# A change to a kernel

A Trainium2 kernel in raw Bass for eight cores. Each change is traced through the code before it is run; then its result is given, and at the end why.

## The inputs

From the reference program:

~~~python
kernel_name = 'mk_macaron_d1_jaxref_2048_62271c'
def setup_inputs(seed: int = 0):
    np.random.seed(seed)
    _w = jnp.asarray
    def _L0_attn_setup():
        import jax, jax.numpy as jnp
        import numpy as np
        B, T, D, H = (2, 2048, 2048, 16)
        HS = D // H
        key = jax.random.key(seed)
        ks = jax.random.split(key, 5)
        s = 0.02
        return {'x': jax.random.normal(ks[0], (B, T, D), dtype=jnp.float32), 'wq': jax.random.normal(ks[1], (D, D), dtype=jnp.float32) * s, 'wk': jax.random.normal(ks[2], (D, D), dtype=jnp.float32) * s, 'wv': jax.random.normal(ks[3], (D, D), dtype=jnp.float32) * s, 'wo': jax.random.normal(ks[4], (D, D), dtype=jnp.float32) * s}
    _L0_attn_in = _L0_attn_setup()
    def _L0_ffn_setup():
        import jax, jax.numpy as jnp
        import numpy as np
        Q_MAX = 127.0
        def _ste_round(x):
            return x + jax.lax.stop_gradient(jnp.round(x) - x)
        key = jax.random.key(seed)
        k1, k2 = jax.random.split(key)
        B, S, D_IN, D_OUT = (4, 4096, 2048, 2048)
        x = jax.random.normal(k1, (B, S, D_IN), dtype=jnp.float32)
        weight = jax.random.normal(k2, (D_OUT, D_IN), dtype=jnp.float32) / np.sqrt(D_IN)
        return {'x': x, 'weight': weight}
    _L0_ffn_in = _L0_ffn_setup()
    _d = {
        "L0_attn_x": _L0_attn_in["x"],
        "L0_attn_wq": _L0_attn_in["wq"],
        "L0_attn_wk": _L0_attn_in["wk"],
        "L0_attn_wv": _L0_attn_in["wv"],
        "L0_attn_wo": _L0_attn_in["wo"],
        "L0_ffn_weight": _L0_ffn_in["weight"],
    }
    _x0 = _d["L0_attn_x"]
    _d["L0_attn_x"] = jax.random.normal(jax.random.fold_in(jax.random.key(seed), 1), (4, 4096, 2048), dtype=_x0.dtype)
    del _x0
    return _d
~~~

## The kernel

This version passes the check below. Parts that the changes do not touch are left out, as marked.

~~~python
import numpy as np
import concourse.bass as bass
import concourse.mybir as mybir
from concourse.bass_utils import run_bass_kernel_spmd
from contextlib import ExitStack
F32 = mybir.dt.float32
BF16 = mybir.dt.bfloat16
I32 = mybir.dt.int32
AF = mybir.ActivationFunctionType
ALU = mybir.AluOpType
AX = mybir.AxisListType
D = 2048
T = 4096
NT = 32
NIC = 16
H = 16
NHG = H // 2
OWN = 16
EPS = 1e-5
SH = 256.5
WMEAN_INV = 1.0 / (D * D)
def own_tiles(j):
    return [t for t in range(NT) if (0 if (t % 4) in (0, 3) else 1) == j]
MAGIC = 12582912.0
UNITS = [u for t5 in range(8) for u in
         [("k", 0, t5), ("k", 1, t5)] + ([("q", 0, t5), ("q", 1, t5)] if t5 < 4 else [])
         + [("v", tc, t5) for tc in range(4)]]
NU = len(UNITS)
UIDX = {u: n for n, u in enumerate(UNITS)}
NORMED = [n for n, u in enumerate(UNITS) if u[0] != "v"]
NN = len(NORMED)
STEPS = [(qg, dc, side, k) for qg in range(4) for dc in range(2) for side in range(2) for k in range(4 * qg + 4)]
NS = len(STEPS)
FIRST = [s for s in range(NS) if s == 0 or STEPS[s][:2] != STEPS[s - 1][:2]]
NG = len(FIRST)
MASKS = [sum(STEPS[r][3] >= 4 * STEPS[r][0] for r in range(s)) for s in range(NS + 1)]
O_END = [4 * (t + 1) + 4 * max(0, t - 2) for t in range(OWN)]
F_END = [4 * min(t + 3, OWN) + 4 * (t + 1) for t in range(OWN)]
def unit_ends():
    ends, n = [], 0
    for u in range(NU):
        n += 8 if UNITS[u][0] == "v" else 16
        ends.append(n)
        n += u - 2 in NORMED
    return ends, n
UNIT_END, N_FILL = unit_ends()
GROUP_FILL = 8
def filled(s):
    g = sum(f <= s for f in FIRST)
    return GROUP_FILL * g + (N_FILL - GROUP_FILL * NG) * (s + 1) // NS
DONE_AT = [min(s for s in range(NS) if filled(s) >= UNIT_END[u]) for u in range(NU)]
def build():
    nc = bass.Bass("TRN2", target_bir_lowering=False)
    x0 = nc.dram_tensor("x0", [T, D], F32, kind="ExternalInput").ap()
    wqT = nc.dram_tensor("wqT", [D, D], F32, kind="ExternalInput").ap()
    wkT = nc.dram_tensor("wkT", [D, D], F32, kind="ExternalInput").ap()
    wvT = nc.dram_tensor("wvT", [D, D], F32, kind="ExternalInput").ap()
    woT = nc.dram_tensor("woT", [D, D], F32, kind="ExternalInput").ap()
    wfT = nc.dram_tensor("wfT", [D, D], F32, kind="ExternalInput").ap()
    ident_in = nc.dram_tensor("ident_in", [128, 128], F32, kind="ExternalInput").ap()
    maskd_in = nc.dram_tensor("maskd_in", [128, 128], F32, kind="ExternalInput").ap()
    msel_in = nc.dram_tensor("msel_in", [128, OWN], F32, kind="ExternalInput").ap()
    schs_in = nc.dram_tensor("schs_in", [128, 1], F32, kind="ExternalInput").ap()
    y_out = nc.dram_tensor("y_out", [OWN, 128, D], F32, kind="ExternalOutput").ap()
    s_y1own = nc.dram_tensor("s_y1own", [OWN, 128, D], F32, kind="Internal").ap()
    s_ylT = nc.dram_tensor("s_ylT", [NT, 128, NIC * 128], BF16, kind="Internal").ap()
    s_attn = nc.dram_tensor("s_attn", [OWN, 128, D], BF16, kind="Internal").ap()
    s_wq = nc.dram_tensor("s_wq", [NIC, 128, D], BF16, kind="Internal").ap()
    with ExitStack() as ctx:
        def sem(name):
            return ctx.enter_context(nc.semaphore(name))
        def sb(name, shape, dt=F32):
            return ctx.enter_context(nc.sbuf_tensor(name, shape, dt))
        def vec(name):
            return sb(name, [128, 1])
        l_const = sem("l_const")
        l_st = [sem(f"l_st{i}") for i in range(NIC)]
        l_x = [sem(f"l_x{i}") for i in range(5)]
        l_tr = [sem("l_tr0"), sem("l_tr1")]
        l_trx = [sem("l_trx0"), sem("l_trx1")]
        l_ylT = [sem("l_ylT0"), sem("l_ylT1")]
        l_y1st = [sem("l_y1st0"), sem("l_y1st1")]
        l_wqst = sem("l_wqst")
        l_str = [sem(f"l_str{i}") for i in range(3)]
        l_w = [sem("l_w0"), sem("l_w1")]
        l_atst = [sem(f"l_atst{i}") for i in range(4)]
        l_wo = sem("l_wo")
        l_wq = sem("l_wq")
        l_at = [sem("l_at0"), sem("l_at1")]
        l_y = [sem(f"l_y{i}") for i in range(5)]
        l_tr2 = [sem("l_tr2_0"), sem("l_tr2_1")]
        l_out = [sem(f"l_out{i}") for i in range(5)]
        c_v = sem("c_v")
        v_init = sem("v_init")
        v_wabs = sem("v_wabs")
        v_wsum = sem("v_wsum")
        v_wq = sem("v_wq")
        v_mean = sem("v_mean")
        v_r = sem("v_r")
        v_y1 = sem("v_y1")
        v_var2 = sem("v_var2")
        v_nb = sem("v_nb")
# ... lines 103 to 126 left out
        p_wsum = sem("p_wsum")
        p_ffn = sem("p_ffn")
        p_u = sem("p_u")
        p_nrm = sem("p_nrm")
# ... lines 131 to 160 left out
        def at(name, kb, shape, dt=F32):
            return nc.alloc_sbuf_tensor_at(name, shape, dt, offset=a0 + int(kb * 1024))
        wq = at("wq", 0, [128, NIC, D], BF16)
        stage = [at(f"stage{i}", 8 + 8 * i, [128, D]) for i in range(NIC)]
        xbuf = [at(f"xbuf{i}", 64 + 8 * i, [128, D]) for i in range(5)]
        xfirst = [at(f"xfirst{i}", 164 + 8 * i, [128, D]) for i in range(3)]
        y1b = [at(f"y1b{i}", 104 + 8 * i, [128, D]) for i in range(2)]
        y1ln = [at(f"y1ln{i}", 120 + 4 * i, [128, D], BF16) for i in range(2)]
        ylnT = [at(f"ylnT{i}", 128 + 4 * i, [128, NIC, 128], BF16) for i in range(2)]
        xmA = at("xmA", 136, [128, D])
        xqb = [at(f"xqb{i}", 144 + 4 * i, [128, D], BF16) for i in range(2)]
        xqTb = [at(f"xqTb{i}", kb, [128, NIC, 128], BF16) for i, kb in enumerate((152, 156, 192))]
        sqA = at("sqA", 160, [128, D], BF16)
        absA = at("absA", 188, [128, D], BF16)
        def x_of(t):
            return xfirst[t] if t < 3 else xbuf[t % 5]
        def xqT_of(t):
            return xqTb[2] if t == 2 else xqTb[t % 2]
        Kt = [at(f"Kt{i}", 97 * i, [128, 2, T], BF16) for i in range(2)]
        Vh = [at(f"Vh{i}", 97 * i + 16, [128, NT, 2, 129], BF16) for i in range(2)]
# ... lines 181 to 194 left out
        ps = ctx.enter_context(nc.psum_tensor("ps", [128, 4096], F32))
        def bank(i, n=512):
            return ps[:, i * 512:i * 512 + n]
        Sps = [bank(0), bank(1), bank(2)]
        obank = ps[:, 3 * 512:5 * 512].rearrange("p (b f) -> p b f", b=2)[:, :, 0:258].rearrange(
            "p b (l f) -> p b l f", l=2)
        nbank = bank(5)
        pbank = [bank(6), bank(7)]
        blk = ctx.enter_context(nc.Block())
        @blk.sync
        def _(y):
            def load_x(t):
                if t == 3:
                    y.wait_ge(v_wq, 12)
                if t >= 8:
                    y.wait_ge(v_y1, 4 * (t - 5) + 4)
                y.dma_start(x_of(t)[:, :], x0[t * 128:(t + 1) * 128, :]).then_inc(l_x[t % 5], 16)
            def trans_x(t):
                y.wait_ge(a_xq, t + 1)
                if t >= 3:
                    y.wait_ge(p_ffn, 4 * max(t - 2, 1) + 4)
                y.dma_start_transpose(out=xqT_of(t)[:, :, :], in_=xqb[t % 2][:, :]).then_inc(l_trx[t % 2], 16)
            def trans_y(t):
                b = t % 2
                y.wait_ge(a_yln, t + 1)
                if t >= 2:
                    y.wait_ge(l_ylT[b], 16 * (t // 2))
                y.dma_start_transpose(out=ylnT[b][:, :, :], in_=y1ln[b][:, :]).then_inc(l_tr[b], 16)
            def load_stream(m):
                t5 = m % 8
                if m < 8:
                    y.wait_ge(l_ylT[0], 16 * (2 * t5 + 2))
                    y.wait_ge(l_ylT[1], 16 * (2 * t5 + 2))
                if m == 1:
                    y.wait_ge(p_ffn, 4 * NT)
                    y.wait_ge(v_y1, 4 * NT)
                    y.wait_ge(l_wqst, 128)
                if m >= 3:
                    y.wait_ge(p_u, NU * ((m - 3) // 8) + UIDX[("v", 3, (m - 3) % 8)] + 1)
                y.dma_start(ylstr[m % 3].ap().rearrange("p q c n -> p q (c n)"),
                            s_ylT[4 * t5:4 * t5 + 4, :, :].rearrange("q p f -> p q f")).then_inc(l_str[m % 3], 16)
            for n in range(NIC):
                y.dma_start(stage[n][:, :], wfT[n * 128:(n + 1) * 128, :]).then_inc(l_st[n], 16)
                if n in (1, 4, 7):
                    load_x(n // 3)
            for t in range(3):
                trans_x(t)
            load_x(3)
            load_x(4)
            for t in range(2, NT):
                if t + 3 < NT:
                    load_x(t + 3)
                if t + 1 < NT:
                    trans_x(t + 1)
                if t == 2:
                    trans_y(0)
                trans_y(t - 1)
                if t >= 17 and t < 25:
                    c = slice((t - 17) * 2, (t - 17) * 2 + 2)
                    if t == 17:
                        y.wait_ge(v_wq, NIC)
                    y.dma_start(s_wq[c, :, :].rearrange("c p f -> p c f"), wq[:, c, :]).then_inc(l_wqst, 16)
                if t == 26:
                    load_stream(0)
            load_stream(1)
            trans_y(NT - 1)
            def store_attn(hg, qg):
                y.wait_ge(v_att, NG * hg + 2 * qg + 2)
                y.dma_start(s_attn[4 * qg:4 * qg + 4, :, hg * 256:(hg + 1) * 256].rearrange("t p d -> p t d"),
                            attn_sb[:, 4 * qg:4 * qg + 4, :]).then_inc(l_atst[qg], 16)
            def load_at(t):
                y.wait_ge(l_atst[t // 4], 16 * NHG)
                if t == 1:
                    for qg in range(4):
                        y.wait_ge(l_atst[qg], 16 * NHG)
                    y.wait_ge(p_pv, NS * NHG)
                if t >= 2:
                    y.wait_ge(p_c, O_END[t - 2])
                y.dma_start_transpose(out=atb[t % 2][:, :, :], in_=s_attn[t, :, :]).then_inc(l_at[t % 2], 16)
            def load_y(t):
                if t == 2:
                    y.wait_ge(p_pv, NS * NHG)
                if t >= 5:
                    y.wait_ge(l_out[t % 5], 16 * (t // 5))
                y.dma_start(ybuf[t % 5][:, :], s_y1own[t, :, :]).then_inc(l_y[t % 5], 16)
            def trans_xq(t):
                y.wait_ge(a_xq3, t + 1)
                if t >= 2:
                    y.wait_ge(p_c, F_END[t - 2])
                y.dma_start_transpose(out=xq2T[t % 2][:, :, :], in_=xq2b[t % 2][:, :]).then_inc(l_tr2[t % 2], 16)
            def store_out(t):
                y.wait_ge(v_c, F_END[t])
                y.dma_start(y_out[t, :, :], ybuf[t % 5][:, :]).then_inc(l_out[t % 5], 16)
            for m in range(2, 11):
                load_stream(m)
            for hg in range(NHG):
                m0 = 8 * (hg + 1)
                store_attn(hg, 0)
                if hg < NHG - 1:
                    load_stream(m0 + 3)
                    store_attn(hg, 1)
                    load_stream(m0 + 4)
                    load_stream(m0 + 5)
                    store_attn(hg, 2)
                    for m in range(m0 + 6, m0 + 11):
                        if m < 8 * NHG:
                            load_stream(m)
                    store_attn(hg, 3)
                if hg == NHG - 2:
                    y.wait_ge(p_u, NU * NHG)
                    y.wait_ge(p_nrm, NN * NHG)
                    for half in range(2):
                        y.dma_start(wq2[half][:, :, :], s_wq[half * 8:half * 8 + 8, :, :].rearrange("c p f -> p c f")
                                    ).then_inc(l_wq, 16)
                    y.wait_ge(l_y1st[0], 16 * (OWN // 2))
                    y.wait_ge(l_y1st[1], 16 * (OWN // 2))
                    load_y(0)
                    load_y(1)
            store_attn(NHG - 1, 1)
            load_at(0)
            store_attn(NHG - 1, 2)
            store_attn(NHG - 1, 3)
            load_y(2)
            load_at(1)
            for t in range(OWN):
                if t >= 1 and t + 2 < OWN:
                    load_y(t + 2)
                if t + 2 < OWN:
# ... lines 323 to 331 left out
        def _(g):
# ... lines 333 to 335 left out
            g.dma_start(st_schs[:, :], schs_in[:, :]).then_inc(l_const, 16)
            g.wait_ge(v_y1, 12)
            for hg in range(NHG):
                st = hg % 2
                if hg == 1:
                    g.wait_ge(p_ffn, 4 * NT)
                    g.wait_ge(v_y1, 4 * NT)
                    g.wait_ge(l_wqst, 128)
                if hg >= 2:
                    g.wait_ge(p_u, NU * (hg - 1))
                c0 = hg * 256
                for n, src in (("k", wkT), ("v", wvT), ("q", wqT)):
                    g.dma_start(wsl[st][n][:, :, :], src.rearrange("(c p) o -> p c o", p=128)[:, :, c0:c0 + 256]
                                ).then_inc(l_w[st], 16)
            g.wait_ge(p_u, NU * NHG)
            g.wait_ge(p_pv, NS * (NHG - 1))
            g.dma_start(u2[:, :, :], woT.rearrange("(c p) o -> p c o", p=128)).then_inc(l_wo, 16)
        @blk.tensor
        def _(e):
            e.wait_ge(l_const, 64)
            def ffn_chunk(t, oc):
                n = 4 * t + oc
                if oc == 0:
                    e.wait_ge(l_trx[t % 2], 16 * (t // 2 + 1))
                if n >= 8:
                    e.wait_ge(v_y1, n - 7)
                for ic in range(NIC):
                    mm = e.matmul(bank(n % 8), xqT_of(t)[:, ic, :], wq[:, ic, oc * 512:(oc + 1) * 512],
                                  start=(ic == 0), stop=(ic == NIC - 1))
                mm.then_inc(p_ffn, 1)
            e.wait_ge(v_init, 5)
            e.wait_ge(v_wsum, 1)
            e.matmul(bank(5, 1), ones_f[:, :], st_mx[:, :], start=True, stop=True).then_inc(p_wsum, 1)
            e.wait_ge(l_trx[0], 16)
            e.wait_ge(l_trx[1], 16)
            for ic in range(NIC):
                e.wait_ge(v_wq, ic + 1)
                for n in range(8):
                    mm = e.matmul(bank(n), xqT_of(n // 4)[:, ic, :], wq[:, ic, n % 4 * 512:(n % 4 + 1) * 512],
                                  start=(ic == 0), stop=(ic == NIC - 1))
                    if ic == NIC - 1:
                        mm.then_inc(p_ffn, 1)
            for t in range(2, NT):
                for oc in range(4):
                    ffn_chunk(t, oc)
            def projections(hg):
                st = hg % 2
                e.wait_ge(l_w[st], 48 * (hg // 2 + 1))
                for u, (kind, j, t5) in enumerate(UNITS):
                    n = NU * hg + u
                    m = 8 * hg + t5
                    if kind == "k" and j == 0:
                        e.wait_ge(l_str[m % 3], 16 * (m // 3 + 1))
                    if n >= 2:
                        e.wait_ge(v_ev, n - 1)
                    else:
                        e.wait_ge(v_y1, 4 * NT - 1 + n)
                    for ic in range(NIC):
                        if kind == "v":
                            mm = e.matmul(pbank[n % 2][:, 0:256], ylstr[m % 3][:, j, ic, :], wsl[st]["v"][:, ic, :],
                                          start=(ic == 0), stop=(ic == NIC - 1))
                        else:
                            mm = e.matmul(pbank[n % 2], wsl[st][kind][:, ic, j * 128:(j + 1) * 128],
                                          ylstr[m % 3][:, :, ic, :], start=(ic == 0), stop=(ic == NIC - 1))
                        if ic == NIC - 1:
                            mm.then_inc(p_u, 1)
                        if kind != "v" or ic % 2 == 1:
                            yield
                    if u - 2 in NORMED:
                        q = NN * hg + NORMED.index(u - 2)
                        e.wait_ge(a_nsq, q + 1)
                        if q == 0:
                            e.wait_ge(v_y1, 4 * NT)
                        else:
                            e.wait_ge(v_nmax, q)
                        e.matmul(nbank, ones_b[:, :], chsc[q % 2][:, :], start=True, stop=True).then_inc(p_nrm, 1)
                        yield
            def scores(g):
                hg, s = g // NS, g % NS
                qg, dc, side, k = STEPS[s]
                off = max(0, k - 4 * qg) * 128
                kcol = (16 * side + k) * 128
                e.wait_ge(v_ev, NU * hg + 1 + max(UIDX[("q", dc, qg)], UIDX[("k", dc, 4 * side + k // 4)]))
                if g >= 3:
                    e.wait_ge(a_exp, g - 2)
                e.matmul(Sps[g % 3][:, off:512], Kt[hg % 2][:, dc, kcol:kcol + 128],
                         Qt[hg % 2][:, dc, qg * 512 + off:qg * 512 + 512], start=True, stop=True).then_inc(p_s, 1)
            def values(g):
# ... lines 424 to 430 left out
                if k >= 4 * qg:
                    e.wait_ge(v_mask, MASKS[NS] * hg + MASKS[s] + 1)
                for li in range(max(0, k - 4 * qg), 4):
                    mm = e.matmul(obank[:, li // 2, li % 2, :], Pt[g % 4][:, li * 128:(li + 1) * 128],
                                  Vh[hg % 2][:, kt, dc, :], start=(s in FIRST and li % 2 == 0),
                                  stop=(side == 1 and k == 4 * qg + li), skip_group_check=True)
                mm.then_inc(p_pv, 1)
            for _ in projections(0):
# ... lines 439 to 441 left out
            for hg in range(NHG):
                fill = projections(hg + 1) if hg + 1 < NHG else iter(())
                for s in range(NS):
                    g = NS * hg + s
                    if g + 2 < NS * NHG:
                        scores(g + 2)
                    n_fill = filled(s) - (filled(s - 1) if s else 0)
                    for _ in range(n_fill - n_fill // 2):
                        next(fill, None)
# ... lines 451 to 458 left out
            def o_tile(t):
                nonlocal n_c
                e.wait_ge(l_at[t % 2], 16 * (t // 2 + 1))
                if t == 0:
                    e.wait_ge(l_wo, 16)
                for oc in range(4):
                    if n_c >= 8:
                        e.wait_ge(v_c, n_c - 7)
                    for ic in range(NIC):
                        mm = e.matmul(bank(n_c % 8), atb[t % 2][:, ic, :], u2[:, ic, oc * 512:(oc + 1) * 512],
                                      start=(ic == 0), stop=(ic == NIC - 1))
                    mm.then_inc(p_c, 1)
                    n_c += 1
            def f_tile(t):
                nonlocal n_c
                e.wait_ge(l_tr2[t % 2], 16 * (t // 2 + 1))
                if t == 0:
                    e.wait_ge(l_wq, 32)
                for oc in range(4):
                    if n_c >= 8:
                        e.wait_ge(v_c, n_c - 7)
                    for ic in range(NIC):
                        mm = e.matmul(bank(n_c % 8), xq2T[t % 2][:, ic, :],
                                      wq2[ic // 8][:, ic % 8, oc * 512:(oc + 1) * 512],
                                      start=(ic == 0), stop=(ic == NIC - 1))
                    mm.then_inc(p_c, 1)
# ... lines 485 to 493 left out
        def _(a):
            a.wait_ge(v_init, 5)
            def xm_of(t):
                a.wait_ge(v_mean, t + 1)
                if t >= 1:
                    a.wait_ge(a_xq, t)
                a.activation(out=negm[:, :], in_=mv[:, 0:1], func=AF.Copy, scale=-1.0).then_inc(a_negm, 1)
                a.wait_ge(a_negm, t + 1)
                a.activation(out=xmA[:, :], in_=x_of(t)[:, :], func=AF.Identity,
                             bias=negm[:, 0:1]).then_inc(a_xm, 1)
            def sig_of(t):
                if t >= 1:
                    a.wait_ge(v_r, t)
                a.activation(out=sig1[:, :], in_=mv[:, 1:2], func=AF.Sqrt, bias=st_eps[:, 0:1]).then_inc(a_sig, 1)
            def xq_of(t):
                a.wait_ge(v_r, t + 1)
                if t >= 2:
                    a.wait_ge(l_trx[t % 2], 16 * (t // 2))
                a.activation(out=xqb[t % 2][:, :], in_=xmA[:, :], func=AF.Copy, bias=-MAGIC).then_inc(a_xq, 1)
            def square_of(t):
                a.wait_ge(v_y1, 4 * t + 4)
                if t >= 1:
                    a.wait_ge(a_sq, t)
                a.activation(out=sqA[:, :], in_=y1b[t % 2][:, :], func=AF.Square,
                             accum_out=sq2[t % 2][:, :]).then_inc(a_sq, 1)
            def sig2_of(t):
                a.wait_ge(v_var2, t + 1)
                a.activation(out=sig2[:, :], in_=var2[:, :], func=AF.Sqrt, bias=st_eps[:, 0:1]).then_inc(a_sig2, 1)
            def yln_of(t):
                b = t % 2
                a.wait_ge(v_nb, t + 1)
                if t >= 2:
                    a.wait_ge(l_tr[b], 16 * (t // 2))
                a.activation(out=y1ln[b][:, :], in_=y1b[b][:, :], func=AF.Identity, scale=inv2[b][:, 0:1],
                             bias=nb2[b][:, 0:1]).then_inc(a_yln, 1)
            def store_y1(t):
                a.wait_ge(v_y1, 4 * t + 4)
                a.dma_start(s_y1own[t, :, :], y1b[t % 2][:, :]).then_inc(l_y1st[t % 2], 16)
            def store_ylT(t):
                a.wait_ge(l_tr[t % 2], 16 * (t // 2 + 1))
                a.dma_start(s_ylT[t, :, :], ylnT[t % 2].ap().rearrange("p c n -> p (c n)")).then_inc(l_ylT[t % 2], 16)
            for n in range(0, NIC, 2):
                a.wait_ge(l_st[n], 16)
                if n >= 2:
                    a.wait_ge(a_wabs, n // 2)
                a.activation(out=absA[:, :], in_=stage[n][:, :], func=AF.Abs,
                             accum_out=wabs[:, n:n + 1]).then_inc(a_wabs, 1)
                if n in (4, 8, 12):
                    a.wait_ge(l_x[n // 4 - 1], 16)
                    xm_of(n // 4 - 1)
                    sig_of(n // 4 - 1)
                if n in (6, 10, 14):
                    xq_of(n // 4 - 1)
            a.wait_ge(v_wsum, 2)
            for c in range(NIC):
                a.activation(out=stage[c][:, :], in_=stage[c][:, :], func=AF.Copy,
                             scale=wsc_inv[:, 0:1]).then_inc(a_z, 1)
            xm_of(3)
            sig_of(3)
            square_of(0)
            xq_of(3)
            sig2_of(0)
            yln_of(0)
            store_y1(0)
            for t in range(2, NT):
                square_of(t - 1)
                if t - 1 < OWN:
                    store_y1(t - 1)
                if t + 2 < NT:
                    xm_of(t + 2)
                    sig_of(t + 2)
                sig2_of(t - 1)
                yln_of(t - 1)
                if t + 2 < NT:
                    xq_of(t + 2)
                store_ylT(t - 2)
            square_of(NT - 1)
            sig2_of(NT - 1)
            yln_of(NT - 1)
            store_ylT(NT - 2)
            store_ylT(NT - 1)
            def square_norm(hg, i):
                u = NORMED[i]
                kind, j, t5 = UNITS[u]
                q = NN * hg + i
                a.wait_ge(v_ev, NU * hg + u + 1)
                if q >= 2:
                    a.wait_ge(p_nrm, q - 1)
                src = (Kt if kind == "k" else Qt)[hg % 2]
                a.activation(out=chsc[q % 2][:, :], in_=src[:, j, t5 * 512:(t5 + 1) * 512],
                             func=AF.Square).then_inc(a_nsq, 1)
            a.wait_ge(a_sq, NT)
            def exp_bias(hg):
                a.wait_ge(v_nprod, hg + 1)
                a.activation(out=root[:, :], in_=nprod[:, :], func=AF.Sqrt).then_inc(a_root, 1)
                a.wait_ge(a_root, hg + 1)
                a.activation(out=negc[hg % 2][:, :], in_=root[:, :], func=AF.Copy, scale=-1.0).then_inc(a_negc, 1)
            for i in range(NN):
                square_norm(0, i)
            exp_bias(0)
            a.wait_ge(l_tr[0], 16 * (NT // 2))
            a.wait_ge(l_tr[1], 16 * (NT // 2))
            for hg in range(NHG):
                i = 0
                a.wait_ge(a_negc, hg + 1)
                for s, (qg, dc, side, k) in enumerate(STEPS):
                    g = NS * hg + s
                    off = max(0, k - 4 * qg) * 128
                    a.wait_ge(p_s, g + 1)
                    if g >= 4:
                        a.wait_ge(p_pv, g - 3)
                    a.activation(out=Pt[g % 4][:, off:512], in_=Sps[g % 3][:, off:512], func=AF.Exp,
                                 bias=negc[hg % 2][:, dc:dc + 1]).then_inc(a_exp, 1)
                    while hg + 1 < NHG and i < NN and (DONE_AT[NORMED[i]] + 3 <= s or s == NS - 1):
                        square_norm(hg + 1, i)
                        i += 1
                    if hg + 1 < NHG and s == min(NS - 1, DONE_AT[NORMED[-1] + 2] + 3):
                        exp_bias(hg + 1)
            a.wait_ge(p_pv, NS * NHG)
# ... lines 613 to 628 left out
        def _(v):
            n_c = 0
            def seq(ins):
                nonlocal n_c
                n_c += 1
                ins.then_inc(c_v, 1)
                v.wait_ge(c_v, n_c)
# ... lines 636 to 641 left out
            def stats_of(t):
                x = x_of(t)
                v.wait_ge(l_x[t % 5], 16 * (t // 5 + 1))
                for q in range(4):
                    ins = v.bn_stats(bn6[:, q, :], x[:, q * 512:(q + 1) * 512])
                seq(ins)
                if t >= 1:
                    v.wait_ge(a_sig, t)
                v.bn_aggr(mv[:, :], bn6.ap().rearrange("p a b -> p (a b)")).then_inc(v_mean, 1)
            def absmax_of(t):
                v.wait_ge(a_xm, t + 1)
                seq(v.reduce_max(st_am[:, :], xmA[:, :], axis=AX.X, apply_absolute_value=True))
                v.wait_ge(a_sig, t + 1)
                seq(v.reciprocal(st_inv[:, :], sig1[:, :]))
                seq(v.tensor_scalar(out=st_a[:, :], in0=sig1[:, :], scalar1=1e-8, scalar2=st_am[:, 0:1],
                                    op0=ALU.mult, op1=ALU.max))
                seq(v.tensor_scalar(out=st_ra[:, :], in0=st_a[:, :], scalar1=1.0 / 127.0, scalar2=None,
                                    op0=ALU.mult))
                seq(v.reciprocal(st_g[:, :], st_ra[:, :]))
            def round_of(t):
                v.tensor_scalar(out=xmA[:, :], in0=xmA[:, :], scalar1=st_g[:, 0:1], scalar2=MAGIC,
                                op0=ALU.mult, op1=ALU.add).then_inc(v_r, 1)
            def scale_of(t):
                seq(v.scalar_tensor_tensor(out=st_stb[t % 4][:, :], in0=st_a[:, :], scalar=st_inv[:, 0:1],
                                           in1=wscB[:, :], op0=ALU.mult, op1=ALU.mult))
            def y1_of(t, oc):
                b = t % 2
                v.wait_ge(p_ffn, 4 * t + oc + 1)
                if oc == 0 and t >= 2:
                    if t - 2 < OWN:
                        v.wait_ge(l_y1st[b], 16 * (t // 2))
                    v.wait_ge(a_yln, t - 1)
                c = slice(oc * 512, (oc + 1) * 512)
                v.scalar_tensor_tensor(out=y1b[b][:, c], in0=bank((4 * t + oc) % 8), scalar=st_stb[t % 4][:, 0:1],
                                       in1=x_of(t)[:, c], op0=ALU.mult, op1=ALU.add,
                                       accum_out=sum4[b][:, oc:oc + 1]).then_inc(v_y1, 1)
            def mean2_of(t):
                b = t % 2
                v.wait_ge(v_y1, 4 * t + 4)
                if t >= 2:
                    v.wait_ge(a_yln, t - 1)
                seq(v.reduce_sum(cs2[b][:, :], sum4[b][:, :], axis=AX.X))
                seq(v.tensor_scalar(out=st_msq[:, :], in0=cs2[b][:, :], scalar1=cs2[b][:, 0:1],
                                    scalar2=1.0 / (D * D), op0=ALU.mult, op1=ALU.mult))
            def var2_of(t):
                v.wait_ge(a_sq, t + 1)
                v.scalar_tensor_tensor(out=var2[:, :], in0=sq2[t % 2][:, :], scalar=1.0 / D, in1=st_msq[:, :],
                                       op0=ALU.mult, op1=ALU.subtract).then_inc(v_var2, 1)
            def scale2_of(t):
                b = t % 2
                v.wait_ge(a_sig2, t + 1)
                seq(v.reciprocal(inv2[b][:, :], sig2[:, :]))
                v.tensor_scalar(out=nb2[b][:, :], in0=cs2[b][:, :], scalar1=inv2[b][:, 0:1], scalar2=-1.0 / D,
                                op0=ALU.mult, op1=ALU.mult).then_inc(v_nb, 1)
# ... lines 696 to 711 left out
            seq(v.tensor_scalar(out=wsc[:, :], in0=bank(5, 1), scalar1=WMEAN_INV, scalar2=1e-6,
                                op0=ALU.mult, op1=ALU.max))
            v.reciprocal(wsc_inv[:, :], wsc[:, :]).then_inc(v_wsum, 1)
            seq(v.tensor_scalar(out=wscB[:, :], in0=wsc[:, :], scalar1=0.5, scalar2=st_r127[:, 0:1],
# ... lines 716 to 718 left out
            for c in range(NIC):
                v.wait_ge(a_z, c + 1)
                seq(v.tensor_scalar(out=wq[:, c, :], in0=stage[c][:, :], scalar1=MAGIC, scalar2=MAGIC,
                                    op0=ALU.add, op1=ALU.subtract))
                v.tensor_scalar(out=wq[:, c, :], in0=wq[:, c, :], scalar1=1.0, scalar2=-1.0,
                                op0=ALU.min, op1=ALU.max).then_inc(v_wq, 1)
            stats_of(3)
            v.wait_ge(v_wq, NIC)
            for oc in range(4):
                y1_of(0, oc)
            mean2_of(0)
            absmax_of(3)
            round_of(3)
            scale_of(3)
            for oc in range(3):
                y1_of(1, oc)
            var2_of(0)
            scale2_of(0)
# ... lines 737 to 745 left out
                    absmax_of(t + 2)
                y1_of(t, 1)
                if t + 2 < NT:
                    round_of(t + 2)
                    scale_of(t + 2)
                y1_of(t, 2)
            y1_of(NT - 1, 3)
            mean2_of(NT - 1)
            var2_of(NT - 1)
            scale2_of(NT - 1)
            v.wait_ge(p_ffn, 4 * NT)
            v.wait_ge(l_wqst, 128)
            v.wait_ge(l_y1st[0], 16 * (OWN // 2))
            v.wait_ge(l_y1st[1], 16 * (OWN // 2))
            v.wait_ge(a_sq, NT)
            v.wait_ge(l_const, 64)
            seq(v.memset(Vh[0][:, :, :, 128:129], 1.0))
            def evacuate(hg, u):
                kind, j, t5 = UNITS[u]
                n = NU * hg + u
                v.wait_ge(p_u, n + 1)
                pb = pbank[n % 2]
                if kind == "k":
                    v.tensor_copy(Kt[hg % 2][:, j, t5 * 512:(t5 + 1) * 512], pb).then_inc(v_ev, 1)
                elif kind == "q":
                    v.tensor_scalar(out=Qt[hg % 2][:, j, t5 * 512:(t5 + 1) * 512], in0=pb,
                                    scalar1=st_schs[:, 0:1], scalar2=None, op0=ALU.mult).then_inc(v_ev, 1)
                else:
                    v.tensor_copy(Vh[hg % 2][:, 4 * t5 + j, :, 0:128],
                                  pb[:, 0:256].rearrange("p (h f) -> p h f", h=2)).then_inc(v_ev, 1)
            def norm_max(hg, i):
                kind, j, t5 = UNITS[NORMED[i]]
                v.wait_ge(p_nrm, NN * hg + i + 1)
                col = 8 * j + t5 if kind == "k" else 16 + 4 * j + t5
                v.reduce_max(nmx[:, col:col + 1], nbank, axis=AX.X).then_inc(v_nmax, 1)
            def norm_product(hg):
                v.wait_ge(v_nmax, NN * (hg + 1))
                v.reduce_max(kmax[:, :], nmx[:, 0:16].rearrange("p (h n) -> p h n", h=2), axis=AX.X)
                seq(v.reduce_max(qmax[:, :], nmx[:, 16:24].rearrange("p (h n) -> p h n", h=2), axis=AX.X))
                if hg >= 1:
                    v.wait_ge(a_negc, hg)
                v.tensor_mul(nprod[:, :], kmax[:, :], qmax[:, :]).then_inc(v_nprod, 1)
            def unit(hg, u):
                evacuate(hg, u)
                if u - 2 in NORMED:
                    norm_max(hg, NORMED.index(u - 2))
                    if u - 2 == NORMED[-1]:
                        norm_product(hg)
            def mask(g):
                hg, s = g // NS, g % NS
                qg, dc, side, k = STEPS[s]
                if k >= 4 * qg:
                    c0 = (k - 4 * qg) * 128
                    p = Pt[g % 4]
                    v.wait_ge(a_exp, g + 1)
                    if side == 0:
                        v.tensor_mul(p[:, c0:c0 + 128], p[:, c0:c0 + 128], maskd[:, :]).then_inc(v_mask, 1)
                    else:
                        v.tensor_scalar(out=p[:, c0:c0 + 128], in0=p[:, c0:c0 + 128], scalar1=msel[:, k:k + 1],
                                        scalar2=None, op0=ALU.mult).then_inc(v_mask, 1)
            def normalise(n):
                hg, s = n // NG, FIRST[n % NG]
                qg, dc = STEPS[s][:2]
                v.wait_ge(p_pv, NS * hg + (FIRST + [NS])[n % NG + 1])
                seq(v.reciprocal(rsum[:, :, :], obank[:, :, :, 128]))
                if hg >= 1 and dc == 0:
                    v.wait_ge(l_atst[qg], 16 * hg)
                v.tensor_tensor(attn_sb[:, 4 * qg:4 * qg + 4, dc * 128:(dc + 1) * 128].rearrange(
                                    "p (b l) f -> p b l f", b=2), obank[:, :, :, 0:128],
                                rsum.ap().unsqueeze(3).broadcast_to([128, 2, 2, 128]), op=ALU.mult).then_inc(v_att, 1)
            for u in range(NU):
                unit(0, u)
            v.wait_ge(l_tr[0], 16 * (NT // 2))
            v.wait_ge(l_tr[1], 16 * (NT // 2))
            seq(v.memset(Vh[1][:, :, :, 128:129], 1.0))
            for hg in range(NHG):
                u = 0
                for s in range(NS):
                    mask(NS * hg + s)
                    if s in FIRST and hg + s > 0:
                        normalise(NG * hg + FIRST.index(s) - 1)
                    while hg + 1 < NHG and u < NU and DONE_AT[u] < s:
                        unit(hg + 1, u)
                        u += 1
                while hg + 1 < NHG and u < NU:
                    unit(hg + 1, u)
                    u += 1
# ... lines 833 to 836 left out
            def o_chunks(t):
                nonlocal n_chunk
                yb = ybuf[t % 5]
                v.wait_ge(l_y[t % 5], 16 * (t // 5 + 1))
                for oc in range(4):
                    c = slice(oc * 512, (oc + 1) * 512)
                    v.wait_ge(p_c, n_chunk + 1)
                    n_chunk += 1
                    v.tensor_tensor(yb[:, c], bank((n_chunk - 1) % 8), yb[:, c], op=ALU.add).then_inc(v_c, 1)
                    v.wait_ge(v_c, n_chunk)
                    ins = v.bn_stats(bn6[:, oc, :], yb[:, c])
                seq(ins)
                if t >= 1:
                    v.wait_ge(a_sig3, t)
                seq(v.bn_aggr(mv[:, :], bn6.ap().rearrange("p a b -> p (a b)")))
                v.tensor_scalar(out=negm[:, :], in0=mv[:, 0:1], scalar1=-1.0, scalar2=None,
                                op0=ALU.mult).then_inc(v_mean3, 1)
            def quantise(t):
# ... lines 855 to 858 left out
                seq(v.tensor_scalar(out=st_a[:, :], in0=st_am[:, :], scalar1=st_inv[:, 0:1], scalar2=1e-8,
                                    op0=ALU.mult, op1=ALU.max))
                seq(v.reciprocal(st_ra[:, :], st_a[:, :]))
                seq(v.tensor_scalar(out=st_g[:, :], in0=st_ra[:, :], scalar1=127.0, scalar2=st_inv[:, 0:1],
# ... lines 863 to 866 left out
            def f_chunks(t):
                nonlocal n_chunk
                yb = ybuf[t % 5]
                for oc in range(4):
                    c = slice(oc * 512, (oc + 1) * 512)
                    v.wait_ge(p_c, n_chunk + 1)
                    n_chunk += 1
                    v.scalar_tensor_tensor(out=yb[:, c], in0=bank((n_chunk - 1) % 8), scalar=st_stb[t % 4][:, 0:1],
                                           in1=yb[:, c], op0=ALU.mult, op1=ALU.add).then_inc(v_c, 1)
# ... lines 876 to 881 left out
            f_chunks(OWN - 1)
    return nc
def host_inputs(x, wq, wk, wv, wo, wf):
    x = np.asarray(x, dtype=np.float32)
    wts = {n: np.ascontiguousarray(np.asarray(w, dtype=np.float32).T)
# ... lines 887 to 921 left out
~~~

## The check

Each version is built for the chip and then run in the instruction-level simulator with its race detector on. The run must end, and the outputs must be finite and agree with the reference within bounds. A version can fail by a data race, a semaphore race, a deadlock, NaN or inf, wrong values, a read of memory that it has not written, or a refusal by the build. The simulator fills memory that was never written with NaN and refuses most reads of bytes that still belong to an earlier tile.

## Change 1, to the kernel above

~~~diff
--- before.py
+++ after.py
@@ -22,6 +22,9 @@
 def own_tiles(j):
     return [t for t in range(NT) if (0 if (t % 4) in (0, 3) else 1) == j]
 MAGIC = 12582912.0
+ORDER = [t // 2 + OWN * (t % 2) for t in range(NT)]
+def is_own(t):
+    return ORDER[t] < OWN
 UNITS = [u for t5 in range(8) for u in
          [("k", 0, t5), ("k", 1, t5)] + ([("q", 0, t5), ("q", 1, t5)] if t5 < 4 else [])
          + [("v", tc, t5) for tc in range(4)]]
@@ -79,7 +82,7 @@
         l_tr = [sem("l_tr0"), sem("l_tr1")]
         l_trx = [sem("l_trx0"), sem("l_trx1")]
         l_ylT = [sem("l_ylT0"), sem("l_ylT1")]
-        l_y1st = [sem("l_y1st0"), sem("l_y1st1")]
+        l_y1st = sem("l_y1st")
         l_wqst = sem("l_wqst")
         l_str = [sem(f"l_str{i}") for i in range(3)]
         l_w = [sem("l_w0"), sem("l_w1")]
@@ -208,11 +211,11 @@
                     y.wait_ge(v_wq, 12)
                 if t >= 8:
                     y.wait_ge(v_y1, 4 * (t - 5) + 4)
-                y.dma_start(x_of(t)[:, :], x0[t * 128:(t + 1) * 128, :]).then_inc(l_x[t % 5], 16)
+                y.dma_start(x_of(t)[:, :], x0[ORDER[t] * 128:(ORDER[t] + 1) * 128, :]).then_inc(l_x[t % 5], 16)
             def trans_x(t):
                 y.wait_ge(a_xq, t + 1)
                 if t >= 3:
-                    y.wait_ge(p_ffn, 4 * max(t - 2, 1) + 4)
+                    y.wait_ge(p_ffn, 4 * (t - 2) + 4)
                 y.dma_start_transpose(out=xqT_of(t)[:, :, :], in_=xqb[t % 2][:, :]).then_inc(l_trx[t % 2], 16)
             def trans_y(t):
                 b = t % 2
@@ -223,8 +226,7 @@
             def load_stream(m):
                 t5 = m % 8
                 if m < 8:
-                    y.wait_ge(l_ylT[0], 16 * (2 * t5 + 2))
-                    y.wait_ge(l_ylT[1], 16 * (2 * t5 + 2))
+                    y.wait_ge(l_ylT[t5 // 4], 16 * (4 * (t5 % 4) + 4))
                 if m == 1:
                     y.wait_ge(p_ffn, 4 * NT)
                     y.wait_ge(v_y1, 4 * NT)
@@ -239,25 +241,40 @@
                     load_x(n // 3)
             for t in range(3):
                 trans_x(t)
-            load_x(3)
+            for c in range(0, NIC, 2):
+                if c == 10:
+                    load_x(3)
+                y.wait_ge(v_wq, c + 2)
+                y.dma_start(s_wq[c:c + 2, :, :].rearrange("c p f -> p c f"), wq[:, c:c + 2, :]).then_inc(l_wqst, 16)
             load_x(4)
+            def store_ylT(t):
+                y.wait_ge(l_tr[t % 2], 16 * (t // 2 + 1))
+                y.dma_start(s_ylT[ORDER[t], :, :], ylnT[t % 2].ap().rearrange("p c n -> p (c n)")).then_inc(l_ylT[t % 2], 16)
+            def store_y1(t):
+                y.wait_ge(v_y1, 4 * t + 4)
+                y.dma_start(s_y1own[ORDER[t], :, :], y1b[t % 2][:, :]).then_inc(l_y1st, 16)
+            store_y1(0)
             for t in range(2, NT):
                 if t + 3 < NT:
                     load_x(t + 3)
                 if t + 1 < NT:
                     trans_x(t + 1)
+                if is_own(t - 1):
+                    store_y1(t - 1)
                 if t == 2:
                     trans_y(0)
+                if t == 3:
+                    store_ylT(0)
+                if t >= 3:
+                    store_ylT(t - 2)
                 trans_y(t - 1)
-                if t >= 17 and t < 25:
-                    c = slice((t - 17) * 2, (t - 17) * 2 + 2)
-                    if t == 17:
-                        y.wait_ge(v_wq, NIC)
-                    y.dma_start(s_wq[c, :, :].rearrange("c p f -> p c f"), wq[:, c, :]).then_inc(l_wqst, 16)
                 if t == 26:
                     load_stream(0)
             load_stream(1)
+            load_stream(2)
+            store_ylT(NT - 2)
             trans_y(NT - 1)
+            store_ylT(NT - 1)
             def store_attn(hg, qg):
                 y.wait_ge(v_att, NG * hg + 2 * qg + 2)
                 y.dma_start(s_attn[4 * qg:4 * qg + 4, :, hg * 256:(hg + 1) * 256].rearrange("t p d -> p t d"),
@@ -285,7 +302,7 @@
             def store_out(t):
                 y.wait_ge(v_c, F_END[t])
                 y.dma_start(y_out[t, :, :], ybuf[t % 5][:, :]).then_inc(l_out[t % 5], 16)
-            for m in range(2, 11):
+            for m in range(3, 11):
                 load_stream(m)
             for hg in range(NHG):
                 m0 = 8 * (hg + 1)
@@ -306,8 +323,7 @@
                     for half in range(2):
                         y.dma_start(wq2[half][:, :, :], s_wq[half * 8:half * 8 + 8, :, :].rearrange("c p f -> p c f")
                                     ).then_inc(l_wq, 16)
-                    y.wait_ge(l_y1st[0], 16 * (OWN // 2))
-                    y.wait_ge(l_y1st[1], 16 * (OWN // 2))
+                    y.wait_ge(l_y1st, 16 * OWN)
                     load_y(0)
                     load_y(1)
             store_attn(NHG - 1, 1)
@@ -357,8 +373,7 @@
                 n = 4 * t + oc
                 if oc == 0:
                     e.wait_ge(l_trx[t % 2], 16 * (t // 2 + 1))
-                if n >= 8:
-                    e.wait_ge(v_y1, n - 7)
+                e.wait_ge(v_y1, n - 7)
                 for ic in range(NIC):
                     mm = e.matmul(bank(n % 8), xqT_of(t)[:, ic, :], wq[:, ic, oc * 512:(oc + 1) * 512],
                                   start=(ic == 0), stop=(ic == NIC - 1))
@@ -376,8 +391,10 @@
                     if ic == NIC - 1:
                         mm.then_inc(p_ffn, 1)
             for t in range(2, NT):
-                for oc in range(4):
-                    ffn_chunk(t, oc)
+                ffn_chunk(t, 0)
+                ffn_chunk(t, 1)
+                ffn_chunk(t, 2)
+                ffn_chunk(t, 3)
             def projections(hg):
                 st = hg % 2
                 e.wait_ge(l_w[st], 48 * (hg // 2 + 1))
@@ -386,10 +403,10 @@
                     m = 8 * hg + t5
                     if kind == "k" and j == 0:
                         e.wait_ge(l_str[m % 3], 16 * (m // 3 + 1))
-                    if n >= 2:
+                    if n < 2:
+                        e.wait_ge(v_y1, 4 * NT - 1 + n)
+                    else:
                         e.wait_ge(v_ev, n - 1)
-                    else:
-                        e.wait_ge(v_y1, 4 * NT - 1 + n)
                     for ic in range(NIC):
                         if kind == "v":
                             mm = e.matmul(pbank[n % 2][:, 0:256], ylstr[m % 3][:, j, ic, :], wsl[st]["v"][:, ic, :],
@@ -526,12 +543,6 @@
                     a.wait_ge(l_tr[b], 16 * (t // 2))
                 a.activation(out=y1ln[b][:, :], in_=y1b[b][:, :], func=AF.Identity, scale=inv2[b][:, 0:1],
                              bias=nb2[b][:, 0:1]).then_inc(a_yln, 1)
-            def store_y1(t):
-                a.wait_ge(v_y1, 4 * t + 4)
-                a.dma_start(s_y1own[t, :, :], y1b[t % 2][:, :]).then_inc(l_y1st[t % 2], 16)
-            def store_ylT(t):
-                a.wait_ge(l_tr[t % 2], 16 * (t // 2 + 1))
-                a.dma_start(s_ylT[t, :, :], ylnT[t % 2].ap().rearrange("p c n -> p (c n)")).then_inc(l_ylT[t % 2], 16)
             for n in range(0, NIC, 2):
                 a.wait_ge(l_st[n], 16)
                 if n >= 2:
@@ -554,11 +565,8 @@
             xq_of(3)
             sig2_of(0)
             yln_of(0)
-            store_y1(0)
             for t in range(2, NT):
                 square_of(t - 1)
-                if t - 1 < OWN:
-                    store_y1(t - 1)
                 if t + 2 < NT:
                     xm_of(t + 2)
                     sig_of(t + 2)
@@ -566,12 +574,9 @@
                 yln_of(t - 1)
                 if t + 2 < NT:
                     xq_of(t + 2)
-                store_ylT(t - 2)
             square_of(NT - 1)
             sig2_of(NT - 1)
             yln_of(NT - 1)
-            store_ylT(NT - 2)
-            store_ylT(NT - 1)
             def square_norm(hg, i):
                 u = NORMED[i]
                 kind, j, t5 = UNITS[u]
@@ -668,8 +673,8 @@
                 b = t % 2
                 v.wait_ge(p_ffn, 4 * t + oc + 1)
                 if oc == 0 and t >= 2:
-                    if t - 2 < OWN:
-                        v.wait_ge(l_y1st[b], 16 * (t // 2))
+                    if is_own(t - 2):
+                        v.wait_ge(l_y1st, 16 * (t // 2))
                     v.wait_ge(a_yln, t - 1)
                 c = slice(oc * 512, (oc + 1) * 512)
                 v.scalar_tensor_tensor(out=y1b[b][:, c], in0=bank((4 * t + oc) % 8), scalar=st_stb[t % 4][:, 0:1],
@@ -755,8 +760,7 @@
             scale2_of(NT - 1)
             v.wait_ge(p_ffn, 4 * NT)
             v.wait_ge(l_wqst, 128)
-            v.wait_ge(l_y1st[0], 16 * (OWN // 2))
-            v.wait_ge(l_y1st[1], 16 * (OWN // 2))
+            v.wait_ge(l_y1st, 16 * OWN)
             v.wait_ge(a_sq, NT)
             v.wait_ge(l_const, 64)
             seq(v.memset(Vh[0][:, :, :, 128:129], 1.0))
~~~

### Trace

1. The diff, hunk by hunk.
- `ORDER` and `is_own` are new. Even t maps to row tile t/2 and odd t to 16 + t//2, so `is_own` means t is even.
- `l_y1st` becomes one semaphore instead of two.
- `load_x` takes rows by `ORDER[t]`. `trans_x` drops its `max`.
- `load_stream` waits on one parity of `l_ylT`.
- The `s_wq` stores move from trips 17 to 24 to before `load_x(4)`, with `load_x(3)` at c == 10.
- `store_ylT` and `store_y1` move from ACT to SP. `load_stream(2)` moves ahead of `trans_y(31)`.
- The remaining `l_y1st` waits become `16 * OWN` or `is_own(t - 2)`.
- The tensor queue's hunks rewrite a guard, a loop and a branch.

2. The rewrites first. `trans_x` uses the wait only for t >= 3, where t - 2 >= 1, so `max` changed nothing. `ffn_chunk` runs for t >= 2 only, so n >= 8 always held. The four calls equal the loop, and the `n < 2` branch is the old one inverted.

3. Do tiles land in the right rows? `ORDER` gives 0, 16, 1, 17, ..., 15, 31, each row tile once. Loading, `s_ylT[ORDER[t]]` and `s_y1own[ORDER[t]]` use the same map. `s_y1own` has 16 rows; stored t are 0 and t - 1 for odd t from 3 to 31, that is 0, 2, ..., 30, giving rows 0 to 15. Later readers index by position as before, so values agree and no index leaves the tensor.

4. `l_y1st` as one semaphore: can two stores be in flight and fill each other's count? Tile 2 waits `l_y1st >= 16 * (2 // 2)` = 16, one store (t = 0). Tile 16 waits 128: stores 0 to 14, eight of them. Tile 30 waits 240: fifteen stores. `store_y1(t)` waits `v_y1 >= 4t + 4`, and those writes to `y1b[0]` came only after the previous store's full count. At most one store is therefore in flight, and each wait can be met in one way only. The Trainium skill's DMA page warns about two DMAs sharing a semaphore; that case does not arise.

5. `y1b[1]` holds odd tiles, which no DMA reads now. Its reuse by `y1_of(t)` is held by `a_yln >= t - 1`, after both the square and the normalising read of tile t - 2 on ACT. The final waits of 256 match 16 stores.

6. The early `s_wq` stores. At c = 0 SP waits `v_wq >= 2`; at c = 14 it waits 16. The eight stores give 128, matching every `l_wqst` wait. Each DMA reads chunks whose second `tensor_scalar` has completed.
 `load_x(3)` writes 88 to 96 KB, which was `stage[10]`; it still waits `v_wq >= 12`. `load_x(4)` at 96 KB was `stage[11]`, now after 16. Can SP block what produces `v_wq`? DVE's sixteen chunks wait only `a_z`, ACT's `a_z` follows `v_wsum`, and neither needs `load_x(3)`. `stats_of(3)` comes after the sixteenth chunk. No cycle forms.

7. SP before its loop: `store_y1(0)` waits `v_y1 >= 4`. DVE reaches it after `stats_of(3)`, whose load is issued, and PE's first block, which needs `v_wq` 16 and the first two transposes. `y1_of(1)` and `var2_of(0)` need nothing later on SP.

8. First trips of the SP loop.
- t = 2: `load_x(5)`, `trans_x(3)`, `trans_y(0)`, `trans_y(1)`.
- t = 3: `load_x(6)`, `trans_x(4)`, `store_y1(2)`, `store_ylT(0)`, `store_ylT(1)`, `trans_y(2)`.
 `trans_y(2)` waits `l_ylT[0] >= 16`; `store_ylT(0)` is ahead of it, so that closes. `store_y1(2)` waits `v_y1 >= 12`. `y1_of(2, 3)` needs PE tile 2, `trans_x(2)` and `l_y1st` 16 from `store_y1(0)`; all were issued. DVE's later stats of tile 5 need `load_x(5)`, issued at t = 2. Part of DVE's loop (lines 737 to 745) is left out; even with `stats_of(t + 2)` ahead of the last chunk of tile t - 1, its load is issued one SP trip earlier.

9. Middle trip t = 17: `load_x(20)` waits `v_y1 >= 64` (tile 15), `trans_x(18)` waits `a_xq` 19, `store_y1(16)` waits `v_y1` 68, `store_ylT(15)` waits `l_tr[1]` 128 (`trans_y(15)`, issued at t = 16), `trans_y(16)` waits `l_ylT[0]` 128 (stores 0 to 14, issued). Tile 16's y1 needs `a_yln` 15, so `yln_of(14)`, which needs `l_tr[0]` 112 from `trans_y(12)`. All are behind SP.

10. Tail. t = 31: `store_y1(30)`, `store_ylT(29)`, `trans_y(30)`. Then `load_stream(1)` waits `v_y1` 128; tile 31 needs `a_yln` 30, hence `trans_y(27)`, long issued. `load_stream(2)` waits `l_ylT[0]` 192, the even tiles 0 to 22. Next come `store_ylT(30)`, `trans_y(31)` with `l_ylT[1]` 240 from stores up to 29, and `store_ylT(31)`. Thirty-two stores in all, none missing. `range(3, 11)` then issues the rest once.

11. New `load_stream` counts. For t5 = 0 to 3, rows 4·t5 to 4·t5 + 3 are even tiles up to 8·t5 + 6, which are 4·t5 + 4 stores of parity 0. For t5 = 4 to 7 the same counts hold in parity 1. At t5 = 3 the wait is `l_ylT[0]` 256, at 7 it is `l_ylT[1]` 256. Each parity has one store in flight, because the next transpose into `ylnT[b]` waits the earlier store; an intermediate count therefore means full landing.

12. Does losing one parity open a reuse hazard? `Vh1` spans 113 to 129.125 KB and touches `ylnT0` at 128. Its memset on DVE follows all units of hg 0, hence streams 3 and 7, hence both parities at 256. The explicit `l_tr` waits cover `y1ln`. Closed by `unit(0, u)` preceding that memset.

13. ACT lost `l_tr` waits that preceded `square_norm(0, 0)`. `yln_of` keeps its own `l_tr` wait, `square_of` its own `v_y1`. `Pt` is written only after the kept `a.wait_ge(l_tr...)` pair. Where `chsc` lies is left out; `a.wait_ge(a_sq, NT)` in front of it points to an overlap with `sqA` rather than `y1ln`, without proving it.

14. `load_stream(2)` now runs before `trans_y(31)`'s wait on `a_yln` 32. If `ylstr[2]` lay over `y1b` or `sqA`, this would race with tile 31's square. The offsets are left out. SP's guards at m == 1 (`p_ffn`, `v_y1`, `l_wqst`) fit the region of `wq` and `xbuf`, and they precede m = 2 in SP's queue. Even the earlier order never waited for the last transposes or stores to finish. No printed line shows an overlap.

15. Weighing: counts, orders, indices and progress all close. The riskiest new access is the early write of `ylstr[2]`, guarded by the three waits at m == 1 ahead of it, though its placement is unseen. ACT's `chsc` is the lesser unseen risk. The forecast is a pass.

Verdict before the run: it passes the check (chance of passing: 86 in 100).

### Result

The version passed the check. It also gave the right result on a Trainium2 chip.

## Why change 1 passed

A near version failed with a data race:

~~~text
PsumBankConflict: PSUM bank conflict (core 0): DVE READ(ps) and the earlier PE WRITE(ps) both use PSUM bank 6, partitions 0-31, and nothing orders them: the earlier instruction is PE instruction #2053 and engine DVE is only synchronized with PE instructions through #2033.
Prior Instruction I-3131 :  PE Matmult out=[dt.float32@ps_set+3072:[[4096, 128], [1, 512]]] in=[dt.bfloat16@ylstr0_94_set+384:[[8192, 128], [2048, 4], [1, 128]], dt.bfloat16@wk_sl0_88_set+768:[[4096, 128], [1, 128]]] start_tensor_calc=False stop_tensor_calc=False tile_size=(128, 128) tile_position=(0, 0) 
[cut]
~~~

From that version to this one:

~~~diff
--- before.py
+++ after.py
@@ -404,5 +404,7 @@
                     if kind == "k" and j == 0:
                         e.wait_ge(l_str[m % 3], 16 * (m // 3 + 1))
-                    if n >= 2:
+                    if n < 2:
+                        e.wait_ge(v_y1, 4 * NT - 1 + n)
+                    else:
                         e.wait_ge(v_ev, n - 1)
                     for ic in range(NIC):
~~~

The risky handover is from the FFN to the projections in PSUM. `pbank` is `[bank(6), bank(7)]`, and `bank(n % 8)` puts FFN chunks 126 and 127, the last two of tile 31, in those same banks. DVE's `y1_of(31, 2)` and `y1_of(31, 3)` may still have to read them when PE reaches unit 0.

`e.wait_ge(v_y1, 4 * NT - 1 + n)` orders this. Unit 0 waits for 127, the end of chunk 126's read; unit 1 waits for 128. From unit 2 on, `v_ev` takes over. This change only inverts the branch that already stood in the kernel before it, so both waits remain.

The near version lacks that wait for n < 2. Its message names a PE write from `ylstr0` and `wk_sl0` into `ps` at +3072, which is bank 6, against a DVE read. Offsets 384 and 768 both give ic = 3, the fourth matmul of unit 0. PE issues 1 + 128 + 1920 = 2049 matmuls before unit 0, so, counted from 1, #2033 ends chunk 126 and #2053 is that fourth matmul. The DVE read has waited for `p_ffn` 127 and not yet for 128, and it reads bank 6, so it is `y1_of(31, 2)`.

The rule is on the Trainium skill's PSUM page: TensorE writing and VectorE reading one bank and quadrant at once is a collision, and the hardware does not arbitrate.

The trace in hindsight. The forecast was right. Step 2 covers the deciding line: it shows the branch unchanged, without working out the bank 6 and 7 reuse; steps 4 and 11 close the moved semaphores, and their counts hold.

Step 6 is false in "wait only `a_z`": `seq` also waits `c_v` after each first `tensor_scalar`. Step 10 is false in "issues the rest once": `range(3, 11)` covers m = 3 to 10, and later streams come from the `hg` loop.

Step 8 met the left-out DVE lines. Steps 13 and 14 rested on unseen placements of `chsc` and `ylstr`; the pass settles both for the simulator, and the chip run gave the right result.

To carry over. When a guard between two phases is rewritten, map the first units of the new phase onto the PSUM banks last used by the old one, and check that the wait covers the last reader of each bank.
